# A change to a kernel

A Trainium2 kernel in raw Bass. Each change is traced through the code before it is run; then its result is given, and at the end why.

## The inputs

The reference program's inputs, by name, type and shape:

~~~text
x: float32 [128, 128, 128]
adj: float32 [128, 128, 128]
L0_gnn_W1: float32 [5, 128, 256]
L0_gnn_b1: float32 [5, 256]
L0_gnn_W2: float32 [5, 256, 128]
L0_gnn_b2: float32 [5, 128]
L0_gnn_fusion_w: float32 [5]
L0_ffn_Wr: float32 [128, 8]
L0_ffn_br: float32 [8]
L0_ffn_ln_g: float32 [8, 128]
L0_ffn_ln_b: float32 [8, 128]
L0_ffn_W1: float32 [8, 128, 512]
L0_ffn_b1: float32 [8, 512]
L0_ffn_W2: float32 [8, 512, 128]
L0_ffn_b2: float32 [8, 128]
~~~

## The kernel

This version passes the check below. Parts that the changes do not touch are left out, as marked.

~~~python
from contextlib import ExitStack
import concourse.bass as bass
import numpy as np
from concourse import mybir
ALU = mybir.AluOpType
ACT = mybir.ActivationFunctionType
AX_X = mybir.AxisListType.X
F32 = mybir.dt.float32
F16 = mybir.dt.float16
BF16 = mybir.dt.bfloat16
I32 = mybir.dt.int32
B = N = D = 128
GROUPS = [[(0, 25)], [(0, 9)], [(0, 1), (9, 6)], [(6, 3), (12, 3)], [(3, 3), (9, 3)]]
SIZE = [sum(c for _, c in r) for r in GROUPS]
BATCHES = [4, 8, 16, 16, 16]
OFF = [sum(SIZE[:g]) for g in range(6)]
OFF2 = [sum(s * s for s in SIZE[:g]) for g in range(6)]
NG = SIZE[0]
COLS = OFF[5]
HID = 256
ROWS = [BATCHES[g] * SIZE[g] for g in range(5)]
QUADS = [(g, q) for g in range(5) for q in range(B // BATCHES[g] // 4)]
NQ = len(QUADS)
E, H = 8, 512
HC = H // 128
PAIRS = E * (E - 1) // 2
CH = 32
CHUNKS = [(32, 32), (64, 32), (96, 32), (16, 16), (0, 16)]
NC = len(CHUNKS)
FOURS = [(c, j) for c in range(NC) for j in range(CHUNKS[c][1] // 4)]
FIRST4 = [FOURS.index((c, 0)) for c in range(NC)] + [len(FOURS)]
NORMS_AT = {0: 1, 4: 2, 10: 3}
FOURS_AT = {0: (4, 5), 1: (6, 7), 3: (8, 9), 4: (10, 11), 5: (12, 13), 6: (14, 15),
            7: (16, 17), 8: (18, 19), 9: (20, 21), 10: (22, 23), 12: (24, 25), 13: (26, 27)}
ROUTE_AT = {2: 0, 7: 1, 11: 2, 14: 3}
LOGW = 96
MEAN, NBIAS, RSTD, WA, WB, TOKEN = 0, 128, 129, 130, 131, 132
ROW = 133
REGION = B * N // 128 + 1
DUMMY = PAIRS * REGION
TILES = B * N // 128 + PAIRS
RING = 12
AHEAD = 2
BACK = 2
UNITS = 2 * RING
WRING = 8
BLOCK = 4 * H + D
TABLE = TILES + AHEAD
EPS = 1e-5
S64 = 64.0
S4096 = S64 * S64
NOWHERE = 1 << 20
NEG = -1e30
def build(nc, x, adj, gW1, gb1, gW2, gb2, fusion, Wr, br, ln_g, ln_b, W1, b1, W2, b2, out):
    with ExitStack() as ctx:
        def sb(name, shape, dt=F32):
            return ctx.enter_context(nc.sbuf_tensor(name, shape, dt))
        def sem(name):
            return ctx.enter_context(nc.semaphore(name))
        xg_dram = [nc.dram_tensor(f"xg{g}", [B, SIZE[g] * D], F32).ap() for g in range(5)]
        nt_dram = [nc.dram_tensor(f"nt{g}", [B, SIZE[g] ** 2], F32).ap() for g in range(5)]
        go_dram = [nc.dram_tensor(f"go{g}", [B, SIZE[g] * D], F32).ap() for g in range(5)]
        pay_dram = nc.dram_tensor("pay_rows", [(DUMMY + 1) * 128, ROW], F32).ap()
        out_rows = out.rearrange("b n d -> (b n) d")
        bank = [ctx.enter_context(nc.psum_tensor(f"bank{i}", [128, 512], F32)) for i in range(8)]
# ... lines 66 to 68 left out
        gw1 = sb("gw1", [128, 5, HID])
        gw2 = sb("gw2", [128, 5, 2, D])
        gb1s = sb("gb1s", [128, 5, 2])
        wb2 = sb("wb2", [128, 5, D])
        fus = sb("fus", [128, 5])
        fstat = sb("fstat", [128, 4])
        mask = [sb(f"mask{g}", [128, BATCHES[g]]) for g in range(4)]
        xpack = sb("xpack", [128, 2, 4, D])
        npack = sb("npack", [128, 2, 4, NG])
        bd = sb("bd", [128, 2, 4, 128])
        zs = sb("zs", [128, 2, 512])
        hs = sb("hs", [128, 2, 2, 4 * max(ROWS)])
        ss = sb("ss", [128, 2, 4, D])
        gpre = sb("gpre", [128, 4, D])
        gpost = sb("gpost", [128, 2, 4, D])
        stat = sb("stat", [128, CH, 6])
        ln = sb("ln", [128, 2, 6, CH])
        mom = sb("mom", [128, 5, CH])
        y = sb("y", [128, 2, 4, D])
        yT = sb("yT", [128, 2, 512])
        wr = sb("wr", [128, LOGW])
        brb = sb("brb", [128, E])
        rev = sb("rev", [128, E])
# ... lines 92 to 116 left out
        padint = sb("padint", [1, PAIRS], I32)
        padding = sb("padding", [128, ROW])
# ... lines 119 to 121 left out
        split_w = sb("split_w", [128, E * BLOCK // 2])
# ... lines 123 to 125 left out
        b2s = blocks_w[:, :, 4 * H:BLOCK]
# ... lines 127 to 141 left out
        b2f = zs[0:33, :, :].rearrange("p a n -> p (a n)")
        b2hi = bd[0:33, 0, :, :].rearrange("p k n -> p (k n)").bitcast(F16)
# ... lines 144 to 148 left out
        def take(words, dt=F32):
            v = flat[:, at[0]:at[0] + words]
            at[0] += words
            return v if dt == F32 else v.bitcast(dt)
# ... lines 153 to 169 left out
        in_b2 = sem("in_b2")
# ... lines 171 to 173 left out
        go_out = [sem(f"go_out{i}") for i in range(2)]
# ... lines 175 to 179 left out
        pads_out = sem("pads_out")
        consts = sem("consts")
        zeros = sem("zeros")
        vec = sem("vec")
# ... lines 184 to 198 left out
        ss_ready = sem("ss_ready")
        o_ready = sem("o_ready")
        gpre_ready = sem("gpre_ready")
        gpost_ready = sem("gpost_ready")
        gl_added = sem("gl_added")
        gl_early = sem("gl_early")
# ... lines 205 to 211 left out
        exp_ready = sem("exp_ready")
        hot_ready = sem("hot_ready")
        rank_ready = sem("rank_ready")
        rank_taken = sem("rank_taken")
        slots_ready = sem("slots_ready")
        rows_out = sem("rows_out")
        seen_ready = sem("seen_ready")
        w_high = sem("w_high")
        b2_done = sem("b2_done")
        mix_ready = sem("mix_ready")
        w1_ready = sem("w1_ready")
        w_low = sem("w_low")
        cnt_ready = sem("cnt_ready")
        ntile_ready = sem("ntile_ready")
        tincl_ready = sem("tincl_ready")
        vcol_ready = sem("vcol_ready")
        member_ready = sem("member_ready")
        trow_ready = sem("trow_ready")
        table_ready = sem("table_ready")
        in_tile = [sem(f"in_tile{i}") for i in range(RING)]
        out_tile = [sem(f"out_tile{i}") for i in range(RING)]
# ... lines 233 to 236 left out
        w_copied = sem("w_copied")
# ... lines 238 to 240 left out
        split_ready = sem("split_ready")
        e_ready = sem("e_ready")
        half_ready = sem("half_ready")
        row_ready = sem("row_ready")
        row_seen = sem("row_seen")
        ident_ready = sem("ident_ready")
        def load_values(ap, engine, max_val):
            return nc.values_load_multi_w_load_instructions(
                ap, engines=[engine], min_val=0, max_val=max_val,
                skip_runtime_bounds_check_because="the table's entries are clamped when it is made")[1]
        def load_one(ap, engine, max_val):
            return load_values(ap, engine, max_val)[0]
        block = ctx.enter_context(nc.Block())
        def by_pair(t, count):
            return t[:, 0:PAIRS * count].rearrange("p (a n) -> p a n", n=count)
        def square(g, t=acomp):
            return t[:, OFF2[g]:OFF2[g + 1]].rearrange("p (i j) -> p i j", j=SIZE[g])
        def x_bank(s):
            return bank[s % 2][:, 0:D].bitcast(F16)
        @block.sync
        def _(sp):
            for k, (a, b) in enumerate(((0, 9), (9, 17), (17, NG))):
# ... lines 263 to 277 left out
            def write_group(g):
                to = 0
                for first, count in GROUPS[g]:
                    sp.dma_start(xg_dram[g][:, to * D:(to + count) * D],
                                 xn[:, first:first + count, :].rearrange("p i d -> p (i d)")).then_inc(xg_out, 16)
                    to += count
                if g == 0:
                    sp.wait_ge(nt_done, 1)
                sp.dma_start(nt_dram[g], nt_sb[:, OFF2[g]:OFF2[g + 1]]).then_inc(nt_out, 16)
            def load_pack(i):
                g, q = QUADS[i]
                p = ROWS[g]
                if i >= 2:
                    sp.wait_ge(z_ready, i - 1)
                    sp.wait_ge(bd_ready, i - 1)
                rows = xg_dram[g].rearrange("b (i d) -> (b i) d", d=D)[q * 4 * p:(q + 1) * 4 * p, :]
                sp.dma_start(xpack[0:p, i % 2, :, :], rows.rearrange("(k p) d -> p k d", k=4)).then_inc(in_pack[i % 2], 16)
                rows = nt_dram[g].rearrange("b (m n) -> (b m) n", n=SIZE[g])[q * 4 * p:(q + 1) * 4 * p, :]
                sp.dma_start(npack[0:p, i % 2, :, 0:SIZE[g]], rows.rearrange("(k p) n -> p k n", k=4))\
                    .then_inc(in_pack[i % 2], 16)
# ... lines 298 to 312 left out
            for i, (g, q) in enumerate(QUADS):
                p = ROWS[g]
                if i + 2 < NQ:
                    load_pack(i + 2)
                if i == 2:
# ... lines 318 to 322 left out
                if i == 3 + HC:
                    with nc.allow_non_contiguous_dma(reason="small columns of scales and biases"):
                        sp.dma_start(lng[:, :], ln_g.rearrange("e d -> d e")).then_inc(in_experts, 16)
                        sp.dma_start(lnb[:, :], ln_b.rearrange("e d -> d e")).then_inc(in_experts, 16)
                    sp.dma_start(b1f, b1).then_inc(in_experts, 16)
                sp.wait_ge(gpost_ready, i + 1)
                rows = go_dram[g].rearrange("b (i d) -> (b i) d", d=D)[q * 4 * p:(q + 1) * 4 * p, :]
                sp.dma_start(rows.rearrange("(k p) d -> p k d", k=4), gpost[0:p, i % 2, :, :])\
                    .then_inc(go_out[i % 2], 16)
                if i + 1 == NQ or QUADS[i + 1][0] > g:
                    for k in range(2):
                        sp.wait_ge(go_out[k], 16 * ((i + 2 - k) // 2))
                    sp.dma_start(gl[:, OFF[g]:OFF[g + 1], :].rearrange("p i d -> p (i d)"), go_dram[g])\
                        .then_inc(in_gl[g], 16)
            sp.wait_ge(o_ready, NQ)
            for r in (0, 32):
                sp.dma_start(b2f[r:r + 1, :], b2.rearrange("(o e) d -> o (e d)", o=1)).then_inc(in_b2, 16)
            sp.wait_ge(consts, 1)
            sp.dma_start(pay_dram[DUMMY * 128:(DUMMY + 1) * 128, :], padding[:, :]).then_inc(pads_out, 16)
            sp.wait_ge(table_ready, 1)
            for p in range(PAIRS):
                r = sp.value_load(padint[0:1, p:p + 1], min_val=0, max_val=DUMMY * 128 - 128)
                sp.dma_start(pay_dram[bass.ds(r, 128), :], padding[:, :]).then_inc(pads_out, 16)
            sp.wait_ge(pads_out, 16 * (PAIRS + 1))
            sp.wait_ge(rows_out, 16 * N)
            def load_tile(t, s, round_):
                r = load_one(place_of[0:1, bass.ds(t, 1)], mybir.EngineType.SP, DUMMY)
                r = sp.snap(r * 128)
                if round_ is not None:
                    sp.wait_ge(out_tile[s], round_ * 16)
                sp.dma_start(prow[s], pay_dram[bass.ds(r, 128), :]).then_inc(in_tile[s], 16)
            for t in range(RING):
                load_tile(t, t, None)
            with sp.Fori(1, TILES // RING) as i:
                for s in range(RING):
# ... lines 358 to 363 left out
        def _(pool):
            nc.gpsimd.memset(wr[:, :], 0.0).then_inc(wr_zero, 1)
            nc.gpsimd.memset(padding[:, :], 0.0).then_inc(zeros, 1)
            nc.gpsimd.memset(ones16[:, :], 1.0).then_inc(zeros, 1)
            nc.gpsimd.memset(ident[:, :], 0.0).then_inc(zeros, 1)
# ... lines 369 to 372 left out
            nc.gpsimd.memset(epsc[:, :], EPS).then_inc(zeros, 1)
            nc.gpsimd.memset(ones64[:, :], S64).then_inc(zeros, 1)
            nc.gpsimd.memset(pick64, 0.0).then_inc(zeros, 1)
            nc.gpsimd.memset(seen[:, 0, :], 0.0).then_inc(zeros, 1)
# ... lines 377 to 426 left out
            for c, (first, count) in enumerate(CHUNKS):
                pool.wait_ge(slots_ready, c + 1)
                for n in range(first, first + count):
                    nc.gpsimd.indirect_dma_start(
                        out=pay_dram, out_offset=bass.IndirectOffsetOnAxis(ap=slot[:, n:n + 1], axis=0),
                        in_=pay[:, n, :], in_offset=None).then_inc(rows_out, 16)
            last_token = pool.to_reg(B * N - 1)
            def prepare(t, s, i, n):
# ... lines 435 to 448 left out
            def scatter(s, n):
                pool.wait_ge(row_ready, n)
                pool.sem_inc(row_seen, 1)
                nc.gpsimd.indirect_dma_start(
                    out=out_rows, out_offset=bass.IndirectOffsetOnAxis(ap=prow[s][:, TOKEN:TOKEN + 1].bitcast(I32), axis=0),
                    in_=orow[s], in_offset=None, bounds_check=last_token, oob_is_err=False).then_inc(out_tile[s], 16)
            pool.sem_inc(row_ready, 2 * 4)
            pool.wait_ge(rows_out, 16 * N)
            for k in range(2):
                nc.gpsimd.memset(xnt[k][:, 0:1], S64).then_inc(zeros, 1)
            pool.wait_ge(zeros, 21)
            for t in range(AHEAD):
# ... lines 461 to 473 left out
        def _(act):
            own = [0]
            def link(ins):
                own[0] += 1
                ins.then_inc(act_own, 1)
                act.wait_ge(act_own, own[0])
# ... lines 480 to 489 left out
            def root1(c):
                act.wait_ge(var_ready, 2 + 2 * c)
                nc.scalar.activation(ln[:, (c + 1) % 2, 1, :], ln[:, (c + 1) % 2, 0, :], ACT.Sqrt, bias=epsc[:, :]).then_inc(root_ready, 1)
            def root2(c):
                act.wait_ge(var_ready, 3 + 2 * c)
                nc.scalar.activation(ln[:, (c + 1) % 2, 4, :], ln[:, (c + 1) % 2, 3, :], ACT.Sqrt, bias=epsc[:, :]).then_inc(root_ready, 1)
            def normalise(k):
                c, j = FOURS[k]
                act.wait_ge(ln_ready, c + 1)
                if k >= 2:
                    act.wait_ge(yt_ready, k - 1)
                for n in range(4):
                    m = 4 * j + n
                    last = nc.scalar.activation(y[:, k % 2, n, :], pay[:, CHUNKS[c][0] + m, 0:D], ACT.Identity,
                                                bias=ln[:, (c + 1) % 2, 5, m:m + 1], scale=ln[:, (c + 1) % 2, 2, m:m + 1])
                last.then_inc(y_ready, 1)
            def take_yT(k):
                act.wait_ge(yt_ready, k + 1)
                if k >= 2:
                    act.wait_ge(logits_ready, k - 1)
                nc.scalar.activation(yT[:, k % 2, :], bank[5 + k % 2][:, :], ACT.Copy).then_inc(yT_ready, 1)
            def fours(ks):
                for k in ks:
                    normalise(k)
                for k in ks:
                    take_yT(k)
            def gap_exp(c):
                act.wait_ge(gap_ready, c + 1)
                nc.scalar.activation(small[:, 6, :], small[:, 5, :], ACT.Exp).then_inc(exp_ready, 1)
# ... lines 519 to 525 left out
            def quad(i):
                g, q = QUADS[i]
                p4 = 4 * ROWS[g]
                act.wait_ge(h_ready, i + 1)
                if i >= 2:
                    act.wait_ge(s_ready, i - 1)
                for c in range(2):
                    last = nc.scalar.activation(hs[:, i % 2, c, 0:p4], bank[1 + c][:, 0:p4], ACT.Relu,
                                                bias=gb1s[:, g, c:c + 1])
                last.then_inc(hs_ready, 1)
                if i >= 1:
                    post(i - 1)
            def post(i):
                g, q = QUADS[i]
                p = ROWS[g]
                act.wait_ge(gpre_ready, i + 1)
                if i >= 2:
                    act.wait_ge(go_out[i % 2], 16 * (i // 2))
                nc.scalar.activation(gpost[0:p, i % 2, :, :], gpre[0:p, :, :], ACT.Relu).then_inc(gpost_ready, 1)
            def expert_high(e):
                if e == 0:
                    act.wait_ge(in_experts, 16 * (1 + HC + 3))
                    act.wait_ge(gl_added, 1)
                act.wait_ge(w1_ready, e + 1)
                nc.scalar.activation(w1s[:, e, 0, :], bank[7][:, :], ACT.Copy)
                nc.scalar.activation(w2s[:, e, :, 0, :], w2f[:, e, :, :], ACT.Copy, scale=S64).then_inc(w_high, 1)
            act.wait_ge(in_gw, 16 * 5)
            for i in range(NQ):
                quad(i)
                if i in FOURS_AT:
# ... lines 556 to 558 left out
                if i in NORMS_AT:
                    root1(NORMS_AT[i])
                    root2(NORMS_AT[i])
            post(NQ - 1)
            root1(NC - 1)
            root2(NC - 1)
            for k in range(FIRST4[NC - 1], FIRST4[NC], 2):
                fours((k, k + 1))
            gap_exp(NC - 1)
            for e in range(E):
                expert_high(e)
            def take_x(s, n):
                act.wait_ge(xt_ready, n)
                nc.scalar.activation(xT[s % 2], x_bank(s), ACT.Copy).then_inc(xT_taken, 2)
            def gelu(v, n):
                act.wait_ge(hid_ready, n)
                act.wait_ge(split_ready, n)
                nc.scalar.activation(hid[v % 4], bank[2 + v % 4][:, :], ACT.Gelu, scale=1.0 / S4096).then_inc(gelu_ready, 1)
            def high(v, n):
                act.wait_ge(gelu_ready, n)
                act.wait_ge(e_ready, n)
                nc.scalar.activation(hh[v % 4], hid[v % 4], ACT.Copy, scale=S64).then_inc(high_ready, 1)
            act.sem_inc(gelu_ready, 1)
            act.sem_inc(high_ready, 2)
# ... lines 583 to 599 left out
        def _(pe):
            pe.wait_ge(consts, 1)
            pe.wait_ge(in_router, 32)
            def transposes(k):
                c, j = FOURS[k]
                pe.wait_ge(y_ready, k + 1)
                if k >= 2:
                    pe.wait_ge(yT_ready, k - 1)
                for n in range(4):
                    last = nc.tensor.transpose(bank[5 + k % 2][:, n * 128:(n + 1) * 128], y[:, k % 2, n, :], ident[:, :])
                last.then_inc(yt_ready, 1)
            def logits(k):
                c, j = FOURS[k]
                pe.wait_ge(yT_ready, k + 1)
                if j == 0 and c >= 1:
                    pe.wait_ge(logits_taken, c)
                for n in range(4):
                    col = (4 * j + n) * E
                    last = nc.tensor.matmul(bank[7][:, col:col + LOGW], yT[:, k % 2, n * 128:(n + 1) * 128], wr[:, :],
                                            start=True, stop=True)
                last.then_inc(logits_ready, 1)
            def fours(ks):
                for k in ks:
                    transposes(k)
                for k in ks:
                    logits(k)
            def ranks(c):
                pe.wait_ge(hot_ready, c + 1)
                half, n = PAIRS // 2, CHUNKS[c][1]
                for b in range(2):
                    s = slice(b * half, (b + 1) * half)
                    o = bank[5 + b][:, 0:half * n].rearrange("p (a n) -> p a n", n=n)
                    nc.tensor.matmul(o, below[:, :], by_pair(onehot, n)[:, s, :], start=True, stop=False)
                    nc.tensor.matmul(o, ones16[:, :], by_pair(running, n)[:, s, :], start=False, stop=False)
                    last = nc.tensor.matmul(o, ones16[:, :],
                                            seen[:, c, s].rearrange("p (a o) -> p a o", o=1).to_broadcast([128, half, n]),
                                            start=False, stop=True)
                last.then_inc(rank_ready, 1)
            def z(i):
                g, q = QUADS[i]
                p = ROWS[g]
                pe.wait_ge(bd_ready, i + 1)
                if i >= 1:
                    pe.wait_ge(zs_ready, i)
                for k in range(4):
                    last = nc.tensor.matmul(bank[0][:, k * p:(k + 1) * p], xpack[0:p, i % 2, k, :], bd[0:p, i % 2, k, 0:p],
                                            start=True, stop=True)
                last.then_inc(z_ready, 1)
            def h(i):
                g, q = QUADS[i]
                p4 = 4 * ROWS[g]
                pe.wait_ge(zs_ready, i + 1)
                if i >= 1:
                    pe.wait_ge(hs_ready, i)
                for c in range(2):
                    last = nc.tensor.matmul(bank[1 + c][:, 0:p4], gw1[:, g, c * 128:(c + 1) * 128], zs[:, i % 2, 0:p4],
                                            start=True, stop=True)
                last.then_inc(h_ready, 1)
            def s_(i):
                g, q = QUADS[i]
                p = ROWS[g]
                pe.wait_ge(hs_ready, i + 1)
                if i >= 1:
                    pe.wait_ge(ss_ready, i)
                for k in range(4):
                    for c in range(2):
                        last = nc.tensor.matmul(bank[3][0:p, k * D:(k + 1) * D], hs[:, i % 2, c, k * p:(k + 1) * p],
                                                gw2[:, g, c, :], start=(c == 0), stop=(c == 1))
                last.then_inc(s_ready, 1)
            def o(i):
                g, q = QUADS[i]
                p = ROWS[g]
                pe.wait_ge(ss_ready, i + 1)
                if i >= 1:
                    pe.wait_ge(gpre_ready, i)
                for k in range(4):
                    last = nc.tensor.matmul(bank[4][0:p, k * D:(k + 1) * D], bd[0:p, i % 2, k, 0:p], ss[0:p, i % 2, k, :],
                                            start=True, stop=True)
                last.then_inc(o_ready, 1)
            def mix_first(e):
                if e == 0:
                    pe.wait_ge(in_experts, 16 * (1 + HC + 3))
                    pe.wait_ge(logits_taken, NC)
                else:
                    pe.wait_ge(w_low, 2 * e - 1)
                pe.wait_ge(mix_ready, e + 1)
                nc.tensor.matmul(bank[7][:, :], mix[:, e % 2, :], w1f[:, e, :], start=True, stop=False)
                nc.tensor.matmul(bank[7][:, :], pick64[:, e % 2, :], b1f, start=False, stop=True).then_inc(w1_ready, 1)
            fours((0, 1))
            fours((2, 3))
            pe.wait_ge(in_gw, 16 * 5)
            z(0)
            for i in range(NQ):
                if i - 1 in ROUTE_AT:
                    ranks(ROUTE_AT[i - 1])
                h(i)
                if i >= 1:
                    o(i - 1)
                if i + 1 < NQ:
                    z(i + 1)
                s_(i)
                if i in FOURS_AT:
                    if i - 1 in ROUTE_AT:
                        pe.wait_ge(rank_taken, ROUTE_AT[i - 1] + 1)
                    fours(FOURS_AT[i])
            o(NQ - 1)
            for k in range(FIRST4[NC - 1], FIRST4[NC], 2):
                fours((k, k + 1))
            ranks(NC - 1)
            for e in range(E):
                mix_first(e)
            pe.wait_ge(seen_ready, NC)
            nc.tensor.matmul(bank[1][0:PAIRS, 0:1], seen[:, NC, :], ones16[:, 0:1], start=True, stop=True)
            nc.tensor.matmul(bank[2][0:1, 0:PAIRS], ones16[:, 0:1], seen[:, NC, :], start=True, stop=True).then_inc(cnt_ready, 1)
            pe.wait_ge(ntile_ready, 1)
            nc.tensor.matmul(bank[3][0:PAIRS, 0:1], tri[:, :], tcnt[:, 1:2], start=True, stop=True)
            for k in range(3):
                last = nc.tensor.matmul(bank[3][0:PAIRS, 1 + k:2 + k], vrow[:, k, :], one[:, :], start=True, stop=True)
            last.then_inc(tincl_ready, 1)
            pe.wait_ge(member_ready, 1)
            for k in range(3):
                last = nc.tensor.matmul(bank[4][0:1, k * TABLE:(k + 1) * TABLE], tcnt[:, 4 + k:5 + k], inpair[:, :],
                                        start=True, stop=True)
            last.then_inc(trow_ready, 1)
            def turn(s, n):
                pe.wait_ge(xin_ready, n)
                for part in range(2):
                    last = nc.tensor.transpose(x_bank(s)[:, part * D:(part + 1) * D],
                                               xsplit[s % 2][:, part * D:(part + 1) * D], ident16[:, :])
                last.then_inc(xt_ready, 1)
            def first_layer(v, n):
                if v % 2 == 0:
                    pe.wait_ge(xT_taken, n)
                pe.wait_ge(w_copied, n)
                w, x2 = wbuf[v % WRING], xT[v // 2 % 2]
                for c in range(HC):
                    o = bank[2 + v % 4][:, c * 128:(c + 1) * 128]
                    wh, wl = (w[:, part * H + c * 128:part * H + (c + 1) * 128] for part in range(2))
                    nc.tensor.matmul(o, wh, x2[:, 0:D], start=True, stop=False)
                    nc.tensor.matmul(o, wh, x2[:, D:2 * D], start=False, stop=False)
                    last = nc.tensor.matmul(o, wl, x2[:, 0:D], start=False, stop=True)
                last.then_inc(hid_ready, 1)
            def second_layer(v, n):
# ... lines 743 to 745 left out
                o = bank[6 + v // 2 % 2][:, v % 2 * D:(v % 2 + 1) * D]
                nc.tensor.matmul(o, ones64[:, :], w[:, 2 * H:2 * H + D], start=True, stop=False)
                for c in range(HC):
                    wh, wl = (w[:, (2 * c + part) * D:(2 * c + part + 1) * D] for part in range(2))
                    a, b = hh[v % 4][:, c * 128:(c + 1) * 128], hl[v % 4][:, c * 128:(c + 1) * 128]
                    nc.tensor.matmul(o, a, wh, start=False, stop=False)
                    nc.tensor.matmul(o, a, wl, start=False, stop=False)
                    last = nc.tensor.matmul(o, b, wh, start=False, stop=(c == HC - 1))
# ... lines 754 to 756 left out
            pe.wait_ge(ident_ready, 1)
            pe.wait_ge(b2_done, 1)
            turn(0, 1)
            for u in range(UNITS):
# ... lines 761 to 778 left out
        def _(dve):
            own = [0]
            V = nc.vector
            def link(ins):
                own[0] += 1
                ins.then_inc(vec, 1)
                dve.wait_ge(vec, own[0])
            def moments(first, count, r):
                for j in range(count):
                    if first == 0 and count == NG and j in (9, 17):
# ... lines 789 to 797 left out
                link(V.tensor_tensor(mom[:, 4, 0:count], mom[:, 2, 0:count], mom[:, 3, 0:count], ALU.add))
                V.tensor_scalar(ln[:, r, 0, 0:count], mom[:, 4, 0:count], 1.0 / D, None, ALU.mult).then_inc(var_ready, 1)
            dve.wait_ge(in_graph[0], 16)
            moments(0, NG, 0)
# ... lines 802 to 832 left out
            def norms(c):
                first, count = CHUNKS[c]
                r = (c + 1) % 2
                if c < NC - 1:
                    dve.wait_ge(in_chunk[c], 16)
                if c >= 3:
                    dve.wait_ge(gl_early if c == 3 else gl_added, 1)
                if c >= 2:
                    dve.wait_ge(y_ready, FIRST4[c - 1])
                moments(first, count, r)
                dve.wait_ge(root_ready, 3 + 2 * c)
                m = slice(0, count)
                link(V.reciprocal(ln[:, r, 2, m], ln[:, r, 1, m]))
                link(V.tensor_tensor(mom[:, 2, m], ln[:, r, 0, m], ln[:, r, 2, m], ALU.mult))
                V.tensor_tensor(ln[:, r, 3, m], mom[:, 2, m], ln[:, r, 2, m], ALU.mult).then_inc(var_ready, 1)
                V.tensor_scalar(mom[:, 3, m], mom[:, 1, m], -0.5, None, ALU.mult)
                link(V.scalar_tensor_tensor(out=ln[:, r, 5, m], in0=mom[:, 1, m], scalar=-0.5, in1=ln[:, r, 2, m],
                                            op0=ALU.mult, op1=ALU.mult))
                row = pay[:, first:first + count, :]
                dve.wait_ge(root_ready, 4 + 2 * c)
                link(V.reciprocal(mom[:, 4, m], ln[:, r, 4, m]))
                link(V.scalar_tensor_tensor(out=row[:, :, RSTD], in0=mom[:, 4, m], scalar=S64, in1=ln[:, r, 2, m],
                                            op0=ALU.mult, op1=ALU.mult))
                V.tensor_tensor(row[:, :, NBIAS], mom[:, 3, m], row[:, :, RSTD], ALU.mult).then_inc(ln_ready, 1)
            def over(v):
                return v.rearrange("p (n o) -> p n o", o=1).to_broadcast([128, v.shape[1], E])
            def route(c):
                dve.wait_ge(logits_ready, FIRST4[c + 1])
                first, count = CHUNKS[c]
                m = slice(0, count)
                revb = rev[:, :].rearrange("p (o e) -> p o e", o=1).to_broadcast([128, count, E])
                brbb = brb[:, :].rearrange("p (o e) -> p o e", o=1).to_broadcast([128, count, E])
                V.tensor_tensor(logit[:, m, :], bank[7][:, 0:count * E].rearrange("p (n e) -> p n e", e=E), brbb, ALU.add)\
                    .then_inc(logits_taken, 1)
                dve.wait_ge(logits_taken, c + 1)
                for k in range(2):
                    link(V.tensor_reduce(small[:, k, m], logit[:, m, :], AX_X, ALU.max))
                    link(V.tensor_tensor(pick[:, m, :], logit[:, m, :], over(small[:, k, m]), ALU.is_ge))
                    link(V.tensor_tensor(score[:, m, :], pick[:, m, :], revb, ALU.mult))
                    link(V.tensor_reduce(small[:, 2 + k, m], score[:, m, :], AX_X, ALU.max))
                    if k == 0:
                        link(V.tensor_tensor(pick[:, m, :], revb, over(small[:, 2, m]), ALU.is_equal))
                        link(V.scalar_tensor_tensor(out=logit[:, m, :], in0=pick[:, m, :], scalar=NEG,
                                                    in1=logit[:, m, :], op0=ALU.mult, op1=ALU.add))
                V.tensor_tensor(small[:, 5, m], small[:, 1, m], small[:, 0, m], ALU.subtract).then_inc(gap_ready, 1)
                V.tensor_tensor(small[:, 7, m], small[:, 2, m], small[:, 3, m], ALU.max)
                V.tensor_tensor(small[:, 8, m], small[:, 2, m], small[:, 3, m], ALU.min)
                link(V.tensor_tensor(small[:, 9, m], small[:, 2, m], small[:, 3, m], ALU.is_gt))
                V.tensor_scalar(small[:, 10, m], small[:, 7, m], -0.5, E / 2.0, ALU.mult, ALU.add)
                link(V.tensor_tensor(small[:, 11, m], small[:, 7, m], small[:, 8, m], ALU.subtract))
                link(V.scalar_tensor_tensor(out=small[:, 12, m], in0=small[:, 7, m], scalar=E - 1.0,
                                            in1=small[:, 10, m], op0=ALU.add, op1=ALU.mult))
                link(V.scalar_tensor_tensor(out=small[:, 13, m], in0=small[:, 12, m], scalar=-1.0,
                                            in1=small[:, 11, m], op0=ALU.add, op1=ALU.add))
                link(V.tensor_tensor(
                    by_pair(onehot, count), small[:, 13, m].rearrange("p (o n) -> p o n", o=1).to_broadcast([128, PAIRS, count]),
                    pairs[:, :].rearrange("p (a o) -> p a o", o=1).to_broadcast([128, PAIRS, count]), ALU.is_equal))
                flat_size = PAIRS * count
                link(V.tensor_tensor_scan(running[:, 0:flat_size], restart[count][:, :], onehot[:, 0:flat_size], 0.0,
                                          ALU.mult, ALU.add))
                V.tensor_tensor(seen[:, c + 1, :], seen[:, c, :], by_pair(running, count)[:, :, count - 1], ALU.add).then_inc(seen_ready, 1)
                V.tensor_scalar(small[:, 14, m], small[:, 13, m], float(REGION * 128), None, ALU.mult).then_inc(hot_ready, 1)
                dve.wait_ge(exp_ready, c + 1)
                link(V.tensor_scalar(small[:, 10, m], small[:, 6, m], 1.0, S4096, ALU.add, ALU.mult))
                link(V.reciprocal(small[:, 11, m], small[:, 10, m]))
                link(V.tensor_tensor(small[:, 12, m], small[:, 6, m], small[:, 11, m], ALU.mult))
                link(V.tensor_tensor(small[:, 10, m], small[:, 11, m], small[:, 12, m], ALU.subtract))
                link(V.tensor_tensor(small[:, 15, m], small[:, 10, m], small[:, 9, m], ALU.mult))
                row = pay[:, first:first + count, :]
                V.tensor_tensor(row[:, :, WA], small[:, 12, m], small[:, 15, m], ALU.add)
                V.tensor_tensor(row[:, :, WB], small[:, 11, m], small[:, 15, m], ALU.subtract)
            def place(c):
                dve.wait_ge(rank_ready, c + 1)
                half = PAIRS // 2
                first, count = CHUNKS[c]
                m = slice(0, count)
                for b in range(2):
                    s = slice(b * half, (b + 1) * half)
                    last = V.tensor_tensor(by_pair(rank, count)[:, s, :], bank[5 + b][:, 0:half * count].rearrange("p (a n) -> p a n", n=count),
                                           by_pair(onehot, count)[:, s, :], ALU.mult)
                last.then_inc(rank_taken, 1)
                dve.wait_ge(rank_taken, c + 1)
                link(V.tensor_reduce(small[:, 12, m], by_pair(rank, count).rearrange("p a n -> p n a"), AX_X, ALU.add))
                V.tensor_tensor(slot[:, first:first + count], small[:, 12, m], small[:, 14, m], ALU.add)\
                    .then_inc(slots_ready, 1)
            norms(0)
            def add_group(g):
                dve.wait_ge(in_gl[g], 16)
                if g >= 1:
                    dve.wait_ge(gl_early, g)
                col = OFF[g]
                for first, count in GROUPS[g]:
                    v = pay[:, first:first + count, 0:D]
                    last = V.tensor_tensor(v, v, gl[:, col:col + count, :], ALU.add)
                    col += count
                last.then_inc(gl_early if g < 4 else gl_added, 1)
            dve.wait_ge(in_gw, 16 * 5)
            V.tensor_reduce(fstat[:, 0:1], fus[:, :], AX_X, ALU.max, negate=True).then_inc(fmax_ready, 1)
            dve.wait_ge(fexp_ready, 1)
            link(V.reciprocal(fstat[:, 2:3], fstat[:, 1:2]))
            link(V.tensor_scalar(fus[:, :], fus[:, :], fstat[:, 2:3], None, ALU.mult))
            link(V.tensor_tensor(wb2[:, :, :], wb2[:, :, :],
                                 fus[:, :].rearrange("p (g o) -> p g o", o=1).to_broadcast([128, 5, D]), ALU.mult))
            def blocks(i):
                g, q = QUADS[i]
                p, s, n = ROWS[g], SIZE[g], BATCHES[g]
                dve.wait_ge(in_pack[i % 2], 32 * (i // 2 + 1))
                if i >= 2:
                    dve.wait_ge(o_ready, i - 1)
                for k in range(4):
                    last = V.tensor_tensor(
                        bd[0:p, i % 2, k, 0:p].rearrange("p (b n) -> p b n", n=s),
                        npack[0:p, i % 2, k, 0:s].rearrange("p (o n) -> p o n", o=1).to_broadcast([p, n, s]),
                        mask[min(g, 3)][0:p, :].rearrange("p (b o) -> p b o", o=1).to_broadcast([p, n, s]), ALU.mult)
                last.then_inc(bd_ready, 1)
            def take_z(i):
                p4 = 4 * ROWS[QUADS[i][0]]
                dve.wait_ge(z_ready, i + 1)
                if i >= 2:
                    dve.wait_ge(h_ready, i - 1)
                V.tensor_copy(zs[:, i % 2, 0:p4], bank[0][:, 0:p4]).then_inc(zs_ready, 1)
            def take_s(i):
                p = ROWS[QUADS[i][0]]
                dve.wait_ge(s_ready, i + 1)
                if i >= 2:
                    dve.wait_ge(o_ready, i - 1)
                V.tensor_copy(ss[0:p, i % 2, :, :], bank[3][0:p, :].rearrange("p (k d) -> p k d", d=D)).then_inc(ss_ready, 1)
            def take_o(i):
                g = QUADS[i][0]
                p = ROWS[g]
                dve.wait_ge(o_ready, i + 1)
                if i >= 1:
                    dve.wait_ge(gpost_ready, i)
                V.scalar_tensor_tensor(
                    out=gpre[0:p, :, :], in0=bank[4][0:p, :].rearrange("p (k d) -> p k d", d=D),
                    scalar=fus[0:p, g:g + 1],
                    in1=wb2[0:p, g, :].rearrange("p (o d) -> p o d", o=1).to_broadcast([p, 4, D]),
                    op0=ALU.mult, op1=ALU.add).then_inc(gpre_ready, 1)
            def mix_for(e):
                if e == 0:
                    dve.wait_ge(in_experts, 16 * (1 + HC + 3))
                    link(V.tensor_scalar(g64[:, :], lng[:, :], S64, None, ALU.mult))
                elif e >= 2:
                    dve.wait_ge(w1_ready, e - 1)
                V.tensor_scalar(pick64[:, e % 2, 0:1], ident[0:E, e:e + 1], S64, None, ALU.mult)
                link(V.tensor_scalar(mix[:, e % 2, :], ident[:, :], g64[:, e:e + 1], None, ALU.mult))
                link(V.tensor_scalar(mix[0:1, e % 2, :], ones64[0:1, :], lng[0:1, e:e + 1], -1.0, ALU.mult, ALU.mult))
                V.tensor_scalar(mix[:, e % 2, 0:1], lnb[:, e:e + 1], S64, None, ALU.mult).then_inc(mix_ready, 1)
            def expert_low(e):
                dve.wait_ge(w_high, e + 1)
                V.tensor_tensor(w1s[:, e, 1, :], bank[7][:, :], w1s[:, e, 0, :], ALU.subtract).then_inc(w_low, 1)
                V.memset(b2s[:, e, :], 0.0)
                V.scalar_tensor_tensor(out=w2s[:, e, :, 1, :], in0=w2f[:, e, :, :], scalar=S64,
                                       in1=w2s[:, e, :, 0, :], op0=ALU.mult, op1=ALU.subtract).then_inc(w_low, 1)
            blocks(0)
            blocks(1)
            take_z(0)
            for i in range(NQ):
                if i >= 1:
                    take_o(i - 1)
                    if i + 1 < NQ:
                        blocks(i + 1)
                if i + 1 < NQ:
                    take_z(i + 1)
                take_s(i)
                if i - 1 in ROUTE_AT:
                    place(ROUTE_AT[i - 1])
                if i == 10:
                    add_group(0)
                if i in NORMS_AT:
                    norms(NORMS_AT[i])
                if i in ROUTE_AT:
                    route(ROUTE_AT[i])
            take_o(NQ - 1)
            for g in range(1, 5):
                add_group(g)
            norms(NC - 1)
            route(NC - 1)
            place(NC - 1)
            mix_for(0)
            mix_for(1)
            for e in range(E):
                expert_low(e)
                if e + 2 < E:
                    mix_for(e + 2)
            dve.wait_ge(in_b2, 32)
            dve.wait_ge(w_low, 2 * E)
            by_e = (lambda v: v.rearrange("p (e d) -> p e d", e=E))
            V.tensor_scalar(b2s[0:1, :, :], by_e(b2f[0:1, :]), S64, None, ALU.mult)
            link(V.tensor_scalar(b2hi[32:33, 0:E * D], b2f[32:33, :], S64, None, ALU.mult))
            V.scalar_tensor_tensor(out=b2s[32:33, :, :], in0=by_e(b2f[32:33, :]), scalar=S64, in1=by_e(b2hi[32:33, 0:E * D]),
                                   op0=ALU.mult, op1=ALU.subtract).then_inc(b2_done, 1)
            dve.wait_ge(cnt_ready, 1)
            V.tensor_tensor(padint[:, :], bank[2][0:1, 0:PAIRS], padrow[:, 0, :], ALU.add)
            link(V.tensor_scalar(tint[:, 0:1], bank[1][0:PAIRS, 0:1], 127.0, None, ALU.add))
            link(V.tensor_scalar(tint[:, 1:2], tint[:, 0:1], 7, None, ALU.arith_shift_right))
            V.tensor_copy(tcnt[:, 1:2], tint[:, 1:2]).then_inc(ntile_ready, 1)
            dve.wait_ge(tincl_ready, 1)
            link(V.tensor_copy(tcnt[:, 2:3], bank[3][0:PAIRS, 0:1]))
            link(V.tensor_tensor(tcnt[:, 3:4], tcnt[:, 2:3], tcnt[:, 1:2], ALU.subtract))
            V.tensor_copy(tcnt[:, 4:6], bank[3][0:PAIRS, 1:3])
            V.tensor_tensor(tcnt[:, 6:7], bank[3][0:PAIRS, 3:4], tcnt[:, 3:4], ALU.subtract)
            V.tensor_scalar(ahead[:, :], tline[:, :], tcnt[:, 3:4], None, ALU.is_ge)
            link(V.tensor_scalar(inpair[:, :], tline[:, :], tcnt[:, 2:3], None, ALU.is_ge))
            V.tensor_tensor(inpair[:, :], ahead[:, :], inpair[:, :], ALU.subtract).then_inc(member_ready, 1)
            dve.wait_ge(trow_ready, 1)
            V.tensor_copy(experts[:, :, :].rearrange("p t k -> p k t"),
                          bank[4][0:1, 0:2 * TABLE].rearrange("p (k t) -> p k t", k=2))
            link(V.scalar_tensor_tensor(out=ahead[0:1, :], in0=bank[4][0:1, 2 * TABLE:3 * TABLE], scalar=2.0 * DUMMY,
                                        in1=tline[0:1, :], op0=ALU.add, op1=ALU.add))
            V.tensor_scalar(place_of[:, :], ahead[0:1, :], float(DUMMY), None, ALU.min).then_inc(table_ready, 1)
            def copy_weights(t, s):
                pair = load_values(experts[0:1, bass.ds(t, 1), :].rearrange("p t k -> p (t k)"), mybir.EngineType.DVE, E - 1)
                for k in range(2):
                    V.tensor_copy(wbuf[(2 * s + k) % WRING], blocks_w[:, bass.ds(pair[k], 1), :].rearrange("p e w -> p (e w)"))\
                        .then_inc(w_copied, 1)
            def low(v, n):
                dve.wait_ge(high_ready, n)
                V.scalar_tensor_tensor(out=hl[v % 4], in0=hid[v % 4], scalar=S64, in1=hh[v % 4], op0=ALU.mult,
                                       op1=ALU.subtract).then_inc(split_ready, 1)
            def combine(t, s):
                r, b = prow[s % RING], bank[6 + s % 2]
                V.scalar_tensor_tensor(out=orow[s % RING], in0=b[:, 0:D], scalar=r[:, WA:WA + 1], in1=r[:, 0:D],
                                       op0=ALU.mult, op1=ALU.add).then_inc(half_ready, 1)
                dve.wait_ge(half_ready, t + 1)
                V.scalar_tensor_tensor(out=orow[s % RING], in0=b[:, D:2 * D], scalar=r[:, WB:WB + 1], in1=orow[s % RING],
                                       op0=ALU.mult, op1=ALU.add).then_inc(row_ready, 2)
            dve.sem_inc(split_ready, 4)
            dve.wait_ge(rows_out, 16 * N)
            dve.wait_ge(table_ready, 1)
            copy_weights(0, 0)
            for u in range(UNITS):
                t = u // 2
                dve.wait_ge(e_ready, u + 1)
                if u % 2 == 0:
                    copy_weights(t + 1, t + 1)
                    if t >= 3:
                        combine(t - 3, t - 3)
                if u >= 2:
                    low(u - 2, u + 1)
# ... lines 1073 to 1088 left out
_INS = ['x', 'adj', 'L0_gnn_W1', 'L0_gnn_b1', 'L0_gnn_W2', 'L0_gnn_b2', 'L0_gnn_fusion_w', 'L0_ffn_Wr', 'L0_ffn_br',
        'L0_ffn_ln_g', 'L0_ffn_ln_b', 'L0_ffn_W1', 'L0_ffn_b1', 'L0_ffn_W2', 'L0_ffn_b2']
def kernel(**inputs):
# ... lines 1092 to 1097 left out
    for name in _INS:
        a = _np.ascontiguousarray(inputs[name])
        arrays[f"in_{name}"] = a
        args.append(nc.dram_tensor(f"in_{name}", a.shape, _mybir.dt.from_np(a.dtype), kind="ExternalInput").ap())
    args.append(nc.dram_tensor("out_0", (B, N, D), _mybir.dt.float32, kind="ExternalOutput").ap())
# ... lines 1103 to 1106 left out
~~~

## The check

Each version is built for the chip and then run in the instruction-level simulator with its race detector on. The run must end, and the outputs must be finite and agree with the reference within bounds. A version can fail by a data race, a semaphore race, a deadlock, NaN or inf, wrong values, a read of memory that it has not written, or a refusal by the build. The simulator fills memory that was never written with NaN and refuses most reads of bytes that still belong to an earlier tile.

## Change 1, to the kernel above

~~~diff
--- before.py
+++ after.py
@@ -75,11 +75,10 @@
         mask = [sb(f"mask{g}", [128, BATCHES[g]]) for g in range(4)]
         xpack = sb("xpack", [128, 2, 4, D])
         npack = sb("npack", [128, 2, 4, NG])
-        bd = sb("bd", [128, 2, 4, 128])
+        bd = sb("bd", [128, 3, 4, 128])
         zs = sb("zs", [128, 2, 512])
         hs = sb("hs", [128, 2, 2, 4 * max(ROWS)])
         ss = sb("ss", [128, 2, 4, D])
-        gpre = sb("gpre", [128, 4, D])
         gpost = sb("gpost", [128, 2, 4, D])
         stat = sb("stat", [128, CH, 6])
         ln = sb("ln", [128, 2, 6, CH])
@@ -218,6 +217,7 @@
         seen_ready = sem("seen_ready")
         w_high = sem("w_high")
         b2_done = sem("b2_done")
+        b2_cleared = sem("b2_cleared")
         mix_ready = sem("mix_ready")
         w1_ready = sem("w1_ready")
         w_low = sem("w_low")
@@ -247,9 +247,14 @@
         def load_values(ap, engine, max_val):
             return nc.values_load_multi_w_load_instructions(
                 ap, engines=[engine], min_val=0, max_val=max_val,
-                skip_runtime_bounds_check_because="the table's entries are clamped when it is made")[1]
+                skip_runtime_bounds_check_because="the counts that the entries are computed from bound them")[1]
         def load_one(ap, engine, max_val):
             return load_values(ap, engine, max_val)[0]
+        def write_padding(engine, kind, first):
+            engine.wait_ge(table_ready, 1)
+            for p in range(first, PAIRS, 2):
+                r = load_one(padint[0:1, p:p + 1], kind, DUMMY * 128 - 128)
+                engine.dma_start(pay_dram[bass.ds(r, 128), :], padding[:, :]).then_inc(pads_out, 16)
         block = ctx.enter_context(nc.Block())
         def by_pair(t, count):
             return t[:, 0:PAIRS * count].rearrange("p (a n) -> p a n", n=count)
@@ -339,10 +344,7 @@
                 sp.dma_start(b2f[r:r + 1, :], b2.rearrange("(o e) d -> o (e d)", o=1)).then_inc(in_b2, 16)
             sp.wait_ge(consts, 1)
             sp.dma_start(pay_dram[DUMMY * 128:(DUMMY + 1) * 128, :], padding[:, :]).then_inc(pads_out, 16)
-            sp.wait_ge(table_ready, 1)
-            for p in range(PAIRS):
-                r = sp.value_load(padint[0:1, p:p + 1], min_val=0, max_val=DUMMY * 128 - 128)
-                sp.dma_start(pay_dram[bass.ds(r, 128), :], padding[:, :]).then_inc(pads_out, 16)
+            write_padding(sp, mybir.EngineType.SP, 0)
             sp.wait_ge(pads_out, 16 * (PAIRS + 1))
             sp.wait_ge(rows_out, 16 * N)
             def load_tile(t, s, round_):
@@ -539,9 +541,7 @@
                 g, q = QUADS[i]
                 p = ROWS[g]
                 act.wait_ge(gpre_ready, i + 1)
-                if i >= 2:
-                    act.wait_ge(go_out[i % 2], 16 * (i // 2))
-                nc.scalar.activation(gpost[0:p, i % 2, :, :], gpre[0:p, :, :], ACT.Relu).then_inc(gpost_ready, 1)
+                nc.scalar.activation(gpost[0:p, i % 2, :, :], gpost[0:p, i % 2, :, :], ACT.Relu).then_inc(gpost_ready, 1)
             def expert_high(e):
                 if e == 0:
                     act.wait_ge(in_experts, 16 * (1 + HC + 3))
@@ -565,6 +565,7 @@
             for k in range(FIRST4[NC - 1], FIRST4[NC], 2):
                 fours((k, k + 1))
             gap_exp(NC - 1)
+            write_padding(act, mybir.EngineType.Activation, 1)
             for e in range(E):
                 expert_high(e)
             def take_x(s, n):
@@ -642,7 +643,7 @@
                 if i >= 1:
                     pe.wait_ge(zs_ready, i)
                 for k in range(4):
-                    last = nc.tensor.matmul(bank[0][:, k * p:(k + 1) * p], xpack[0:p, i % 2, k, :], bd[0:p, i % 2, k, 0:p],
+                    last = nc.tensor.matmul(bank[0][:, k * p:(k + 1) * p], xpack[0:p, i % 2, k, :], bd[0:p, i % 3, k, 0:p],
                                             start=True, stop=True)
                 last.then_inc(z_ready, 1)
             def h(i):
@@ -673,7 +674,7 @@
                 if i >= 1:
                     pe.wait_ge(gpre_ready, i)
                 for k in range(4):
-                    last = nc.tensor.matmul(bank[4][0:p, k * D:(k + 1) * D], bd[0:p, i % 2, k, 0:p], ss[0:p, i % 2, k, :],
+                    last = nc.tensor.matmul(bank[4][0:p, k * D:(k + 1) * D], bd[0:p, i % 3, k, 0:p], ss[0:p, i % 2, k, :],
                                             start=True, stop=True)
                 last.then_inc(o_ready, 1)
             def mix_first(e):
@@ -706,8 +707,6 @@
             for k in range(FIRST4[NC - 1], FIRST4[NC], 2):
                 fours((k, k + 1))
             ranks(NC - 1)
-            for e in range(E):
-                mix_first(e)
             pe.wait_ge(seen_ready, NC)
             nc.tensor.matmul(bank[1][0:PAIRS, 0:1], seen[:, NC, :], ones16[:, 0:1], start=True, stop=True)
             nc.tensor.matmul(bank[2][0:1, 0:PAIRS], ones16[:, 0:1], seen[:, NC, :], start=True, stop=True).then_inc(cnt_ready, 1)
@@ -721,6 +720,8 @@
                 last = nc.tensor.matmul(bank[4][0:1, k * TABLE:(k + 1) * TABLE], tcnt[:, 4 + k:5 + k], inpair[:, :],
                                         start=True, stop=True)
             last.then_inc(trow_ready, 1)
+            for e in range(E):
+                mix_first(e)
             def turn(s, n):
                 pe.wait_ge(xin_ready, n)
                 for part in range(2):
@@ -937,11 +938,11 @@
                 g, q = QUADS[i]
                 p, s, n = ROWS[g], SIZE[g], BATCHES[g]
                 dve.wait_ge(in_pack[i % 2], 32 * (i // 2 + 1))
-                if i >= 2:
-                    dve.wait_ge(o_ready, i - 1)
+                if i >= 3:
+                    dve.wait_ge(o_ready, i - 2)
                 for k in range(4):
                     last = V.tensor_tensor(
-                        bd[0:p, i % 2, k, 0:p].rearrange("p (b n) -> p b n", n=s),
+                        bd[0:p, i % 3, k, 0:p].rearrange("p (b n) -> p b n", n=s),
                         npack[0:p, i % 2, k, 0:s].rearrange("p (o n) -> p o n", o=1).to_broadcast([p, n, s]),
                         mask[min(g, 3)][0:p, :].rearrange("p (b o) -> p b o", o=1).to_broadcast([p, n, s]), ALU.mult)
                 last.then_inc(bd_ready, 1)
@@ -961,10 +962,10 @@
                 g = QUADS[i][0]
                 p = ROWS[g]
                 dve.wait_ge(o_ready, i + 1)
-                if i >= 1:
-                    dve.wait_ge(gpost_ready, i)
+                if i >= 2:
+                    dve.wait_ge(go_out[i % 2], 16 * (i // 2))
                 V.scalar_tensor_tensor(
-                    out=gpre[0:p, :, :], in0=bank[4][0:p, :].rearrange("p (k d) -> p k d", d=D),
+                    out=gpost[0:p, i % 2, :, :], in0=bank[4][0:p, :].rearrange("p (k d) -> p k d", d=D),
                     scalar=fus[0:p, g:g + 1],
                     in1=wb2[0:p, g, :].rearrange("p (o d) -> p o d", o=1).to_broadcast([p, 4, D]),
                     op0=ALU.mult, op1=ALU.add).then_inc(gpre_ready, 1)
@@ -981,17 +982,16 @@
             def expert_low(e):
                 dve.wait_ge(w_high, e + 1)
                 V.tensor_tensor(w1s[:, e, 1, :], bank[7][:, :], w1s[:, e, 0, :], ALU.subtract).then_inc(w_low, 1)
-                V.memset(b2s[:, e, :], 0.0)
                 V.scalar_tensor_tensor(out=w2s[:, e, :, 1, :], in0=w2f[:, e, :, :], scalar=S64,
                                        in1=w2s[:, e, :, 0, :], op0=ALU.mult, op1=ALU.subtract).then_inc(w_low, 1)
             blocks(0)
             blocks(1)
             take_z(0)
             for i in range(NQ):
+                if i >= 1 and i + 1 < NQ:
+                    blocks(i + 1)
                 if i >= 1:
                     take_o(i - 1)
-                    if i + 1 < NQ:
-                        blocks(i + 1)
                 if i + 1 < NQ:
                     take_z(i + 1)
                 take_s(i)
@@ -1009,19 +1009,6 @@
             norms(NC - 1)
             route(NC - 1)
             place(NC - 1)
-            mix_for(0)
-            mix_for(1)
-            for e in range(E):
-                expert_low(e)
-                if e + 2 < E:
-                    mix_for(e + 2)
-            dve.wait_ge(in_b2, 32)
-            dve.wait_ge(w_low, 2 * E)
-            by_e = (lambda v: v.rearrange("p (e d) -> p e d", e=E))
-            V.tensor_scalar(b2s[0:1, :, :], by_e(b2f[0:1, :]), S64, None, ALU.mult)
-            link(V.tensor_scalar(b2hi[32:33, 0:E * D], b2f[32:33, :], S64, None, ALU.mult))
-            V.scalar_tensor_tensor(out=b2s[32:33, :, :], in0=by_e(b2f[32:33, :]), scalar=S64, in1=by_e(b2hi[32:33, 0:E * D]),
-                                   op0=ALU.mult, op1=ALU.subtract).then_inc(b2_done, 1)
             dve.wait_ge(cnt_ready, 1)
             V.tensor_tensor(padint[:, :], bank[2][0:1, 0:PAIRS], padrow[:, 0, :], ALU.add)
             link(V.tensor_scalar(tint[:, 0:1], bank[1][0:PAIRS, 0:1], 127.0, None, ALU.add))
@@ -1041,6 +1028,20 @@
             link(V.scalar_tensor_tensor(out=ahead[0:1, :], in0=bank[4][0:1, 2 * TABLE:3 * TABLE], scalar=2.0 * DUMMY,
                                         in1=tline[0:1, :], op0=ALU.add, op1=ALU.add))
             V.tensor_scalar(place_of[:, :], ahead[0:1, :], float(DUMMY), None, ALU.min).then_inc(table_ready, 1)
+            V.memset(b2s[:, :, :], 0.0).then_inc(b2_cleared, 1)
+            mix_for(0)
+            mix_for(1)
+            for e in range(E):
+                expert_low(e)
+                if e + 2 < E:
+                    mix_for(e + 2)
+            dve.wait_ge(in_b2, 32)
+            dve.wait_ge(b2_cleared, 1)
+            by_e = (lambda v: v.rearrange("p (e d) -> p e d", e=E))
+            V.tensor_scalar(b2s[0:1, :, :], by_e(b2f[0:1, :]), S64, None, ALU.mult)
+            link(V.tensor_scalar(b2hi[32:33, 0:E * D], b2f[32:33, :], S64, None, ALU.mult))
+            V.scalar_tensor_tensor(out=b2s[32:33, :, :], in0=by_e(b2f[32:33, :]), scalar=S64, in1=by_e(b2hi[32:33, 0:E * D]),
+                                   op0=ALU.mult, op1=ALU.subtract).then_inc(b2_done, 1)
             def copy_weights(t, s):
                 pair = load_values(experts[0:1, bass.ds(t, 1), :].rearrange("p t k -> p (t k)"), mybir.EngineType.DVE, E - 1)
                 for k in range(2):
@@ -1060,6 +1061,8 @@
             dve.sem_inc(split_ready, 4)
             dve.wait_ge(rows_out, 16 * N)
             dve.wait_ge(table_ready, 1)
+            dve.wait_ge(b2_done, 1)
+            dve.wait_ge(w_low, 2 * E)
             copy_weights(0, 0)
             for u in range(UNITS):
                 t = u // 2
~~~

### Trace

1. The diff in order.
   - `bd` goes from 2 to 3 slots; `gpre` goes.
   - `b2_cleared` is added.
   - The bounds-check reason string changes; `write_padding` is added.
   - SP writes even pairs; ACT writes odd pairs before `expert_high`.
   - `post` works in place on `gpost` and loses its `go_out` wait.
   - `z`, `o` and `blocks` index `bd` by `i % 3`; the wait of `blocks` becomes `o_ready, i - 2`.
   - `take_o` writes `gpost[i % 2]` and waits on `go_out`, not `gpost_ready`.
   - `blocks(i + 1)` moves ahead of `take_o(i - 1)`.
   - On PE and DVE the table work moves ahead of the expert work; one memset clears `b2s`.
   - The `w_low` wait moves to just before `copy_weights`, beside a new `b2_done` wait.

2. Space. One `bd` slot is 4 × 128 × 4 = 2048 bytes per partition, and `gpre` was the same. The net is zero.

3. Can `blocks` overwrite a live `bd` slot? NQ = 8+4+2+2+2 = 18. `blocks(3)` uses slot 0, last read by `z(0)` and `o(0)`. It waits for `o_ready` 1, set by `o(0)`; `z(0)` is earlier on PE, whose matmuls complete in program order. `blocks(9)` waits for 7, meaning `o(6)`. `blocks(17)`, slot 2, waits for 15, meaning `o(14)`. The three indices agree. `blocks` writes `[0:p, ..., 0:p]`, exactly the read area, so slot 2 is never read unwritten.

4. Does moving `blocks(i + 1)` up close a cycle? At DVE trip i = 1, `blocks(2)` needs pack 2, which SP issues at its loop 0 after `z_ready` 1 and `bd_ready` 1; both come from earlier work. At i = 9, `blocks(10)` needs pack 10, issued at SP loop 8. SP's loop 7 ends on `gpost_ready` 8, from `post(7)` inside ACT's `quad(8)`. That needs `take_o(7)`, done at DVE trip 8, and `h(8)`, which needs `take_z(8)` from trip 7. `blocks(10)` also needs `o_ready` 8, from `o(7)`, whose `take_s(7)` and `take_o(6)` are past. At i = 16, `blocks(17)` asks for `o(14)` and pack 17 in the same way. No cycle appears in printed lines.

5. The reuse of `gpost`. `take_o(2)` waits `go_out[0]` 16, the store of quad 0; `take_o(9)` waits `go_out[1]` 64, the four odd stores 1, 3, 5, 7; `take_o(17)` waits 128, eight odd stores. Each store follows `gpost_ready`, so the wait covers ACT's in-place write as well as the DMA read. Can two stores share one increment stream? Store i follows `take_o(i)`, which waited for store i−2's full 16, so only one is in flight per semaphore. The Trainium skill's DMA page warns that two in flight can meet a wait early; that condition does not arise.

6. Does the `go_out` wait hang? `take_o(9)`, at DVE trip 10, needs SP's store 7, after `post(7)` in `quad(8)`; its inputs were made by DVE trip 8. Any `fours` ahead of it on ACT uses norms from earlier trips. The wait on SP at group ends asks only for stores already issued. Lines 318-322 at SP's `i == 2` are left out.
   The removed `gpost_ready` wait guarded `gpre`, which no longer exists. Bank 4 remains guarded by `pe.wait_ge(gpre_ready, i)`.

7. The early table work on PE. Banks 1 and 2 were last read by ACT for `hs`; `s_(17)` waited `hs_ready` 18. Bank 3 was last read by `take_s(17)`, and `o(17)` waited `ss_ready` 18. Bank 4 was read by `take_o(17)`; ACT's `post(17)` waited `gpre_ready` 18 before the last `fours`, whose `y_ready` PE waits on. All are closed before the count matmuls.

8. A cycle across the table? ACT stops at `table_ready` after `gap_exp(NC - 1)`. DVE sets it after `cnt_ready`, `tincl_ready` and `trow_ready`. PE sets those after `ranks(NC - 1)` and `seen_ready`, none behind `expert_high`. `route(NC - 1)` needs `exp_ready` 5, which ACT gives before stopping. After it, `mix_for(0)`, `mix_first(0)`, `expert_high(0)`, `expert_low(0)` follow each other; for e = 7, PE waits `w_low` 13, the first increment of `expert_low(6)`. It ends.

9. Padding. SP takes pairs 0,2,...,26 and ACT 1,3,...,27: 14 + 14 + 1 dummy = 29 = `PAIRS + 1`. SP waits only for the total 464, so no partial sum is read. Does ACT see `padding` ready? `table_ready` follows `cnt_ready`, and PE waited `consts` at its start. `padint` precedes `table_ready` on DVE with vec links between. A plain DMA from ACT is HWDGE and legal. The addresses lie in distinct pair regions, past the counted rows.

10. `b2s`. The memset covers `[:, :, :]` before any write; `b2_cleared` is waited before rows 0 and 32 are written. `b2hi` takes 512 words of `bd` slot 0, whose last reader `o(15)` is behind DVE's `o_ready` 18. `b2f` still waits `in_b2`. The removed `w_low` wait guarded the per-expert memset; `w1s`, `w2s` and the bias are now covered by `w_low` 16 and `b2_done` before `copy_weights` reads `blocks_w`.

11. `table_ready` now arrives before the expert work. Can `load_tile` overwrite expert operands? It writes `prow`, also gated by `rows_out` 16·N and all pads. The definitions of `prow`, `flat`, `w1f` and the table scratch are left out. In the earlier version Pool already wrote `xnt` after `rows_out` alone, unordered with experts, and `copy_weights` has the same `rows_out` gate, both consistent with storage freed by the scatter.
    PE still waits `b2_done` before `turn`. That is now behind every DVE read of banks 1 to 4 and 7, so the first-layer banks are free.

12. Nothing printed fails. The riskiest access is the early write of `prow` beside live expert buffers; the printed gate is `sp.wait_ge(rows_out, 16 * N)`, though the storage lines are unseen. Among fully printed accesses it is DVE's write into `gpost`, closed by `dve.wait_ge(go_out[i % 2], 16 * (i // 2))`. The expectation is a pass, with a race through hidden aliasing as the remaining risk.

Verdict before the run: it passes the check (chance of passing: 82 in 100).

### Result

The version passed the check.

## Why change 1 passed

A near version failed with a data race:

~~~text
RaceCondition: Single-core race (core 0)
READ(split_w) without proper synchronization with prior op WRITE(split_w) which is DVE instruction #646, but this READ is only synchronized with DVE instructions through #645.
Prior Instruction I-6105 : DVE TensorScalarPtr wait:S[vec]>=193 out=[dt.float16@split_w_set+559104:[[17408, 1], [2176, 8], [1, 128]]] in=[dt.float32@zs_set+32768:[[1024, 1], [1, 1024]], 64, dt.float16@bd_set+98304:[[3072, 1], [1, 1024]]] op0=AluOpType.mult reverse0=False op1=AluOpType.subtract reverse1=False apply_transpose=False is_tensor_scalar_addr=False is_scalar_tensor_tensor=True is_tensor_tensor_scan=False negate_second_output=False  update:S[b2_done]++1
[cut]
~~~

From that version to this one:

~~~diff
--- before.py
+++ after.py
@@ -218,4 +218,5 @@
         w_high = sem("w_high")
         b2_done = sem("b2_done")
+        b2_cleared = sem("b2_cleared")
         mix_ready = sem("mix_ready")
         w1_ready = sem("w1_ready")
@@ -982,5 +983,4 @@
                 dve.wait_ge(w_high, e + 1)
                 V.tensor_tensor(w1s[:, e, 1, :], bank[7][:, :], w1s[:, e, 0, :], ALU.subtract).then_inc(w_low, 1)
-                V.memset(b2s[:, e, :], 0.0)
                 V.scalar_tensor_tensor(out=w2s[:, e, :, 1, :], in0=w2f[:, e, :, :], scalar=S64,
                                        in1=w2s[:, e, :, 0, :], op0=ALU.mult, op1=ALU.subtract).then_inc(w_low, 1)
@@ -1029,4 +1029,5 @@
                                         in1=tline[0:1, :], op0=ALU.add, op1=ALU.add))
             V.tensor_scalar(place_of[:, :], ahead[0:1, :], float(DUMMY), None, ALU.min).then_inc(table_ready, 1)
+            V.memset(b2s[:, :, :], 0.0).then_inc(b2_cleared, 1)
             mix_for(0)
             mix_for(1)
@@ -1036,5 +1037,5 @@
                     mix_for(e + 2)
             dve.wait_ge(in_b2, 32)
-            dve.wait_ge(w_low, 2 * E)
+            dve.wait_ge(b2_cleared, 1)
             by_e = (lambda v: v.rearrange("p (e d) -> p e d", e=E))
             V.tensor_scalar(b2s[0:1, :, :], by_e(b2f[0:1, :]), S64, None, ALU.mult)
@@ -1061,4 +1062,6 @@
             dve.wait_ge(rows_out, 16 * N)
             dve.wait_ge(table_ready, 1)
+            dve.wait_ge(b2_done, 1)
+            dve.wait_ge(w_low, 2 * E)
             copy_weights(0, 0)
             for u in range(UNITS):
~~~

The place most easily broken is the read of the bias rows by `copy_weights(0, 0)`. Before the change, the biases were written ahead of the table work, so `dve.wait_ge(table_ready, 1)` also covered them: the instruction incrementing `table_ready` came later on the same DVE queue. The change puts the table work first, so that wait no longer covers the bias writes. `dve.wait_ge(b2_done, 1)` takes its place, and `dve.wait_ge(w_low, 2 * E)` beside it covers the low weight halves.

The near version had no `b2_done` wait there; its `w_low` wait stood earlier, ahead of the bias writes, so it could not cover them. Its message names DVE #646, the write to `split_w` that updates `b2_done`, with step 2176 (`BLOCK`) and 8 rows of 128: the `b2s[32:33, :, :]` write. The READ was synchronized only through #645, likely the `link` before it (`vec` >= 193). The printed text does not name the reader; it is likely the copy from `blocks_w`.

The deciding rule, which the message fits if the reader is that copy, is that to the race detector a same-engine read after write on DVE needs a wait or an explicit drain; queue order does not supply it. Timing on the chip was not run. The VectorE page's model would hold a copy starting in another quadrant than that write, so harm from the near version is unsettled.

The trace in hindsight. The forecast was right. Step 10 decided it: "covered by `w_low` 16 and `b2_done` before `copy_weights` reads `blocks_w`" names the `b2_done` wait that the near version lacked; the `w_low` 16 wait it had, only earlier. No step that the verdict rests on is false. Step 4 leaves out that SP's loop 7, the last of group 0, does not end on `gpost_ready` 8: it then waits `go_out` 64 on both semaphores, for stores already issued, so no cycle follows. The counts hold: 18 quads, `go_out` values 16, 64 and 128, `w_low` 13 for e = 7, and 29 padding DMAs giving 464. Step 12 named `gpost` as the riskiest fully printed access and left `b2_done` out. Step 11 rested on left-out storage lines for `prow` and `w1f`, and step 9's distinct pad addresses on left-out `padrow`; the pass settles both doubts in the simulator only.

To carry over. When a block that signals a semaphore is moved ahead of other writes on its DVE queue, check each later reader that had relied on that semaphore for those writes too, and find the wait that now covers the last of them.
